# Transformer layers: layernorm, causal attention and routed gated experts in split precision

A Trainium2 kernel in raw Bass, and a series of changes to it. Each change is traced through the code, then its result is given.

The printed attention phase gives every engine but gpsimd, which has its own loop over batches, the same item list through `run`: `FIRST`, then `BODY` in a `Fori` over batches, then `LAST`. For each of `NG = 4` head groups the tensor engine forms scores for `max`, transposes the maxima, forms scores for `exp`, multiplies probabilities by values in `pv`, and transposes `cx` in `t1`. The scalar engine exponentiates into `probs` and copies `ctx_ps` into `cx`, the vector engine takes the maxima and evacuates four rotating `ra` banks, gpsimd applies the causal mask, and the sync engine moves q, k and v through DRAM. Counting semaphores order the engines; several start with an initial increment so that the first use of a buffer passes. Values are split into high and low parts so that float32r and bf16 matmuls keep near-fp32 accuracy.

## The inputs

The reference program's inputs, by name, type and shape:

~~~text
L0_attn_x: float32 [4, 512, 256]
L0_attn_Wq: float32 [256, 256]
L0_attn_bq: float32 [256]
L0_attn_Wk: float32 [256, 256]
L0_attn_bk: float32 [256]
L0_attn_Wv: float32 [256, 256]
L0_attn_bv: float32 [256]
L0_attn_Wo: float32 [256, 256]
L0_attn_bo: float32 [256]
L0_ffn_Wg: float32 [8, 256, 256]
L0_ffn_Wu: float32 [8, 256, 256]
L0_ffn_Wd: float32 [8, 256, 256]
L0_ffn_Wr: float32 [256, 8]
L0_ffn_temperature: float32 [1]
~~~

## The kernel

This version passes the check below. Parts that the changes do not touch are left out, as marked.

~~~python
import concourse.bass as bass
from concourse import mybir
from contextlib import ExitStack
F32 = mybir.dt.float32
F32R = mybir.dt.float32r
BF16 = mybir.dt.bfloat16
I32 = mybir.dt.int32
ALU = mybir.AluOpType
ACT = mybir.ActivationFunctionType
AX = mybir.AxisListType
P = 128
BATCH, T, D = 4, 512, 256
E, F = 8, 256
H = 16
HD = D // H
KT = D // P
FT = F // P
NT = BATCH * T // P
QT = T // P
EPS = 1e-5
GOLD = 0.36787944117144233
LOWER = 0.21231792754821915
UPPER = 0.5
MASKED = -1.0e30
RSQRT_SEED = float(0x5F3759DF)
class Chain:
    def __init__(self, eng, sem):
        self.eng, self.sem, self.count = eng, sem, 0
    def __call__(self, ins):
        self.count += 1
        ins.then_inc(self.sem, 1)
        self.eng.wait_ge(self.sem, self.count)
def settle(eng, passed):
    eng.sem_inc(passed, 1)
def f32(ap):
    return ap.bitcast(F32)
def emit_rstd(nc, chain, stats, mv, var, rstd, tmp):
    for t in range(NT):
        ins = nc.vector.bn_aggr(mv[:, t, :], stats[:, t, :])
        if t == NT - 1:
            chain(ins)
    chain(nc.vector.tensor_scalar(var[:], mv[:, :, 1], EPS, None, ALU.add))
    chain(nc.vector.tensor_scalar(rstd[:].bitcast(I32), var[:].bitcast(I32), -0.5, RSQRT_SEED,
                                  ALU.mult, ALU.add))
    for _ in range(4):
        chain(nc.vector.tensor_tensor(tmp[:], rstd[:], rstd[:], ALU.mult))
        chain(nc.vector.tensor_tensor(tmp[:], tmp[:], var[:], ALU.mult))
        chain(nc.vector.tensor_scalar(tmp[:], tmp[:], -0.5, 1.5, ALU.mult, ALU.add))
        chain(nc.vector.tensor_tensor(rstd[:], rstd[:], tmp[:], ALU.mult))
def load_phase(nc, A, R):
    with ExitStack() as ctx:
        def sb(name, shape, dt=F32):
            return ctx.enter_context(nc.sbuf_tensor(name, shape, dt))
        def sem(name):
            return ctx.enter_context(nc.semaphore(name))
        NSTAGE = 3
# ... lines 57 to 64 left out
        hi_done, lo_done = sem("ld_hi_done"), sem("ld_lo_done")
        consts = sem("consts")
        own = sem("ld_own")
        wq_t = [A[n].rearrange("(k p) o -> p k o", p=P) for n in ("WqT", "WkT", "WvT", "WoT")]
        with nc.Block() as block:
            @block.sync
            def _(sp):
                for b in range(BATCH):
                    sp.dma_start(R["x"][:, b * QT:(b + 1) * QT, :],
                                 A["x"][b].rearrange("(q p) d -> p q d", p=P)).then_inc(x_in[b], 16)
                for e in range(E):
                    i = e % NSTAGE
                    if e >= NSTAGE:
                        sp.wait_ge(lo_done, 2 * (e - NSTAGE + 1))
                    sp.dma_start(stage_gu[i][:, :, 0:F],
                                 A["Wg"][e].rearrange("(k p) f -> p k f", p=P)).then_inc(expert_in[i], 16)
                    sp.dma_start(stage_gu[i][:, :, F:2 * F],
                                 A["Wu"][e].rearrange("(k p) f -> p k f", p=P)).then_inc(expert_in[i], 16)
                    sp.dma_start(stage_d[i][:, :, :],
                                 A["Wd"][e].rearrange("(k p) d -> p k d", p=P)).then_inc(expert_in[i], 16)
                for w in range(4):
                    sp.dma_start(stage_a[:, w, :, :], wq_t[w]).then_inc(attn_in, 16)
            @block.scalar
            def _(act):
                act.dma_start(stage_r[:, :, :], A["Wr"].rearrange("(k p) e -> p k e", p=P)).then_inc(small_in, 16)
                act.dma_start(R["temp"][:, :], A["temp"]).then_inc(small_in, 16)
                act.dma_start(R["bq"][:, :], A["bq"]).then_inc(small_in, 16)
                act.dma_start(R["bk"][:, :], A["bk"]).then_inc(small_in, 16)
                act.dma_start(R["bv"][:, :], A["bv"]).then_inc(small_in, 16)
                act.dma_start(R["bo"][:, :], A["bo"]).then_inc(small_in, 16)
                for e in range(E):
                    i = e % NSTAGE
                    act.wait_ge(expert_in[i], 48 * (e // NSTAGE + 1))
                    nc.scalar.activation(R["wgu_hi"][:, e, :, :], stage_gu[i][:, :, :], ACT.Copy).then_inc(hi_done, 1)
                    nc.scalar.activation(R["wd"][:, e, :, 0:D], stage_d[i][:, :, :], ACT.Copy).then_inc(hi_done, 1)
                act.wait_ge(attn_in, 64)
                nc.scalar.activation(R["wa"][:, :, :, 0:D].rearrange("p w k d -> p (w k) d"),
                                     stage_a[:, :, :, :].rearrange("p w k d -> p (w k) d"), ACT.Copy).then_inc(hi_done, 1)
                act.wait_ge(small_in, 96)
                nc.scalar.activation(R["wr"][:, :, 0:E], stage_r[:, :, :], ACT.Copy).then_inc(hi_done, 1)
            @block.vector
            def _(dve):
                chain = Chain(dve, own)
                for b in range(BATCH):
                    dve.wait_ge(x_in[b], 16)
                    for q in range(QT):
                        ins = nc.vector.bn_stats(R["stats"][:, b * QT + q, :], R["x"][:, b * QT + q, :])
                chain(ins)
                emit_rstd(nc, chain, R["stats"], R["mv"], R["var"], R["rstd"], R["ntmp"])
                for e in range(E):
                    i = e % NSTAGE
                    dve.wait_ge(hi_done, 2 * e + 1)
                    nc.vector.tensor_tensor(R["wgu_lo"][:, e, :, :], stage_gu[i][:, :, :],
                                            f32(R["wgu_hi"][:, e, :, :]), ALU.subtract).then_inc(lo_done, 1)
                    dve.wait_ge(hi_done, 2 * e + 2)
                    nc.vector.tensor_tensor(R["wd"][:, e, :, D:2 * D], stage_d[i][:, :, :],
                                            f32(R["wd"][:, e, :, 0:D]), ALU.subtract).then_inc(lo_done, 1)
                dve.wait_ge(hi_done, 2 * E + 1)
                nc.vector.tensor_tensor(R["wa"][:, :, :, D:2 * D].rearrange("p w k d -> p (w k) d"),
                                        stage_a[:, :, :, :].rearrange("p w k d -> p (w k) d"),
                                        f32(R["wa"][:, :, :, 0:D]).rearrange("p w k d -> p (w k) d"),
                                        ALU.subtract).then_inc(lo_done, 1)
                dve.wait_ge(hi_done, 2 * E + 2)
                nc.vector.tensor_tensor(R["wr"][:, :, E:2 * E], stage_r[:, :, :],
                                        f32(R["wr"][:, :, 0:E]), ALU.subtract).then_inc(lo_done, 1)
                chain(nc.vector.reciprocal(R["half_rt"][:, :], R["temp"][:, :]))
                chain(nc.vector.tensor_scalar(R["half_rt"][:, :], R["half_rt"][:, :], 0.5, None, ALU.mult))
            @block.gpsimd
            def _(pool):
                chain = Chain(pool, consts)
                chain(nc.gpsimd.memset(R["ident"][:, :], 0.0))
                chain(nc.gpsimd.affine_select(out=R["ident"][:, :], in_=R["ident"][:, :], compare_op=ALU.not_equal,
                                              fill=1.0, base=0, pattern=[[-1, P]], channel_multiplier=1))
                chain(nc.gpsimd.iota(R["expert_no"][:, :], pattern=[[1, E]], base=0, channel_multiplier=0,
                                     allow_small_or_imprecise_dtypes=True))
def ffn_phase(nc, R, out, tag, entry_rstd):
    with ExitStack() as ctx:
        def sb(name, shape, dt=F32):
            return ctx.enter_context(nc.sbuf_tensor(f"{tag}_{name}", shape, dt))
        def sem(name):
            return ctx.enter_context(nc.semaphore(f"{tag}_{name}"))
        def bank(name):
            return ctx.enter_context(nc.psum_tensor(f"{tag}_{name}", [P, 512], F32))
# ... lines 148 to 196 left out
        ROUTE_OPS = 19
        PAIRS = NT // 2
        STEPS = 2 * E
# ... lines 200 to 209 left out
        with nc.Block() as block:
            @block.tensor
            def _(pe):
                mm = nc.tensor.matmul
                def gate_up(t0, k):
                    n = t0 * E + k
                    i, e = (k // E) % 2, k % E
                    if e == 0:
                        pe.wait_ge(xlo_done, (t0 + k // E) + 1)
                    pe.wait_ge(gu_free, n + 1)
                    o = gu_ps[k % 2][:, :]
                    for c in range(KT):
# ... lines 222 to 225 left out
                def transpose_hidden(t0, k):
                    n = t0 * E + k
                    pe.wait_ge(gu_free, n + 3)
                    for c in range(FT):
                        last = nc.tensor.transpose(ht_ps[k % 2][:, c * P:(c + 1) * P],
                                                   hid[k % 2][:, c * P:(c + 1) * P], R["ident"][:, :])
                    last.then_inc(tr_done, 1)
                def down(t0, k):
                    n = t0 * E + k
                    i, e = (k // E) % 2, k % E
                    pe.wait_ge(lo_done, n + 1)
                    if e == 0:
                        pe.wait_ge(out_free, (t0 + k // E) + 1)
                    o, w = out_ps[i], R["wd"]
                    mm(o[:, :], ht_hi[k % 2][:, 0, :], w[:, e, 0, :], start=e == 0, stop=False)
# ... lines 241 to 244 left out
                def main(t0, k, ahead):
                    if ahead >= 2:
                        gate_up(t0, k + 2)
                    if ahead >= 1:
                        transpose_hidden(t0, k + 1)
                    down(t0, k)
                def transpose_x(t, i):
                    pe.wait_ge(ln_done, t + 1)
                    for c in range(KT):
                        last = nc.tensor.transpose(xt_ps[:, c * P:(c + 1) * P], xn[:, c * P:(c + 1) * P],
                                                   R["ident"][:, :])
                    last.then_inc(xtr_done, 1)
                def router(t, i):
                    pe.wait_ge(xlo_done, t + 1)
                    o = xt_ps[:, D:D + 2 * E]
                    for c in range(KT):
# ... lines 261 to 263 left out
                def pre(t, i, e):
                    if e == 1:
                        pe.wait_ge(rz_done, t)
                        transpose_x(t, i)
                    if e == 2:
                        router(t, i)
# ... lines 270 to 273 left out
                transpose_hidden(0, 0)
                weave(main, pre, pe)
            @block.scalar
            def _(act):
                act.sem_inc(down_done, 2)
                def make_silu(t0, k):
                    n = t0 * E + k
                    act.wait_ge(gu_done, n + 1)
                    nc.scalar.activation(silu[k % 2][:, :], gu_ps[k % 2][:, 0:F], ACT.Silu).then_inc(silu_done, 1)
                def hidden_hi(t0, k):
                    n = t0 * E + k
                    act.wait_ge(tr_done, n + 1)
                    act.wait_ge(down_done, n + 1)
                    nc.scalar.activation(ht_hi[k % 2][:, :, :].rearrange("p c t -> p (c t)"),
                                         ht_ps[k % 2][:, 0:F], ACT.Copy).then_inc(hi_done, 1)
                def main(t0, k, ahead):
                    if ahead >= 2:
                        make_silu(t0, k + 2)
                    if ahead >= 1:
                        hidden_hi(t0, k + 1)
                def x_hi(t, i):
                    act.wait_ge(xtr_done, t + 1)
                    nc.scalar.activation(xt_hi[i][:, :, :].rearrange("p c t -> p (c t)"),
                                         xt_ps[:, 0:D], ACT.Copy).then_inc(xhi_done, 1)
                def tanh_sigmoid(t):
                    act.wait_ge(rz_done, t + 1)
                    nc.scalar.activation(th[:, :], z[:, :], ACT.Tanh, scale=R["half_rt"][:, 0:1]).then_inc(th_done, 1)
                def tanh_exp(t):
                    act.wait_ge(nd_done, t + 1)
                    nc.scalar.activation(texp[:, 0, :], ndist[:, :], ACT.Tanh, scale=5.0)
                    nc.scalar.activation(texp[:, 1, :], ndist[:, :], ACT.Tanh, scale=1.0 / 0.6).then_inc(te_done, 1)
                def pre(t, i, e):
                    if e == 1:
                        x_hi(t, i)
                    if e == 3:
                        tanh_sigmoid(t)
                    if e == 4:
                        tanh_exp(t)
                x_hi(0, 0)
                tanh_sigmoid(0)
                tanh_exp(0)
                make_silu(0, 0)
                make_silu(0, 1)
                hidden_hi(0, 0)
                weave(main, pre, act)
            @block.vector
            def _(dve):
                start = Chain(dve, ctx.enter_context(nc.semaphore(f"{tag}_start")))
                if entry_rstd:
                    emit_rstd(nc, start, R["stats"], R["mv"], R["var"], R["rstd"], R["ntmp"])
                dve.sem_inc(gu_free, 2)
                dve.sem_inc(out_free, 2)
                def make_hidden(t0, k):
                    n = t0 * E + k
# ... lines 328 to 341 left out
                def add_tile(t, i):
# ... lines 343 to 346 left out
                    nc.vector.tensor_tensor(xt, out_ps[i][:, D:2 * D], acc[:, :], ALU.add).then_inc(out_free, 1)
                    if out is None:
                        dve.wait_ge(out_free, t + 3)
                        nc.vector.bn_stats(R["stats"][:, t, :], xt)
# ... lines 351 to 357 left out
                def layernorm(t):
                    nc.vector.tensor_scalar(xn[:, :], R["x"][:, t, :], R["mv"][:, t, 0:1], R["rstd"][:, bass.ds(t, 1)],
                                            ALU.subtract, ALU.mult).then_inc(ln_done, 1)
                def x_lo(t, i):
                    dve.wait_ge(xhi_done, t + 1)
                    nc.vector.tensor_tensor(xt_lo[i][:, :, :].rearrange("p c t -> p (c t)"), xt_ps[:, 0:D],
                                            f32(xt_hi[i][:, :, :]).rearrange("p c t -> p (c t)"),
                                            ALU.subtract).then_inc(xlo_done, 1)
                def read_router(t):
                    dve.wait_ge(rmm_done, t + 1)
                    nc.vector.tensor_reduce(out=z[:, :],
                                            in_=xt_ps[:, D:D + 2 * E].rearrange("p (s e) -> p e s", s=2),
                                            axis=AX.X, op=ALU.add).then_inc(rz_done, 1)
                class Link:
                    count = 0
                def link(t, ins):
                    Link.count += 1
                    ins.then_inc(own, 1)
                    dve.wait_ge(own, t * ROUTE_OPS + Link.count)
# ... lines 377 to 439 left out
                weave(main, pre, dve)
            if out is not None:
                @block.sync
                def _(sp):
                    with sp.Fori(0, NT) as t:
                        sp.wait_ge(out_free, t + 3)
                        settle(sp, passed)
                        sp.dma_start(out[bass.ds(t * P, P), :], R["x"][:, t, :]).then_inc(out_sem, 16)
                    sp.wait_ge(out_sem, 16 * NT)
def attn_phase(nc, R, qk_dram, v_dram):
    with ExitStack() as ctx:
        def sb(name, shape, dt=F32):
            return ctx.enter_context(nc.sbuf_tensor(f"at_{name}", shape, dt))
        def sem(name):
            return ctx.enter_context(nc.semaphore(f"at_{name}"))
        def bank(name):
            return ctx.enter_context(nc.psum_tensor(f"at_{name}", [P, 512], F32))
        Q_PARTS = (0, 0, 0, 1, 1, 2)
        K_PARTS = (0, 1, 2, 0, 1, 0)
        NBLK = len(Q_PARTS)
        KROWS = NBLK * HD
        SROWS = KROWS + 2
        GH = 4
        NG = H // GH
        HM = P // HD
        HT = T // 2
        NA, NB = 4, 2
        ra = [bank(f"ra{i}") for i in range(NA)]
        rb = [bank(f"rb{i}") for i in range(NB)]
        ctx_ps = bank("ctx_ps")
        mt_ps = bank("mt_ps")
        xn = sb("xn", [P, D])
        x2_hi = sb("x2_hi", [P, KT, HT], F32R)
        x2_lo = sb("x2_lo", [P, KT, HT], F32R)
        parts = [sb(f"parts{i}", [P, 3, HT], BF16) for i in range(2)]
        rest = sb("rest", [P, HT])
        q_st = sb("q_st", [P, H, T], BF16)
        k_st = sb("k_st", [P, H, T], BF16)
        v_out = sb("v_out", [P, D])
        vg = [sb(f"vg{i}", [P, QT, GH, 2 * HD]) for i in range(2)]
        probs = sb("probs", [P, 2, 5, T])
        v_half = sb("v_half", [P, D])
        work = sb("work", [P, D])
        junk = sb("junk", [P, NA, T], BF16)
        mask = sb("mask", [P, T], BF16)
        mx = [sb(f"mx{i}", [P, GH * QT]) for i in range(2)]
        mp = sb("mp", [GH * QT, 2, P], BF16)
        cx = sb("cx", [P, T])
        rec = sb("rec", [P, QT * GH])
        cn = sb("cn", [P, QT, D])
        ct_hi = sb("ct_hi", [P, KT, P], F32R)
        ct_lo = sb("ct_lo", [P, KT, P], F32R)
        ra_full = sem("ra_full")
        ra_free = sem("ra_free")
        rb_full = sem("rb_full")
        rb_free = sem("rb_free")
        ln_done = sem("ln_done")
        xhi_done = sem("xhi_done")
        qk_h = sem("qk_h")
        qk_m = sem("qk_m")
        qk_l = sem("qk_l")
        v_own = sem("v_own")
        t1_own = sem("t1_own")
        qk_st = [sem(f"qk_st{i}") for i in range(2)]
        v_st = sem("v_st")
        st_ld = [sem(f"st_ld{m}") for m in range(KT)]
        v_ld = [sem(f"v_ld{i}") for i in range(2)]
        mt_full = sem("mt_full")
        mh_done = sem("mh_done")
        ml_done = sem("ml_done")
        mx_ld = [sem(f"mx_ld{g}") for g in range(NG)]
        mk_done = sem("mk_done")
        pv_done = sem("pv_done")
        cx_done = sem("cx_done")
        chi_done = sem("chi_done")
        wo_own = sem("wo_own")
        consts = sem("consts")
        passed = sem("passed")
        passed_pool, passed_sp = sem("passed_pool"), sem("passed_sp")
        LAYOUT = [[(0, 0, 0)], [(1, 0, 0)], [(0, 1, 0), (0, 3, 384)], [(1, 1, 0), (1, 3, 384)],
                  [(0, 2, 0), (1, 2, 256)]]
        WHERE = {(h, j): (k, c) for k, row in enumerate(LAYOUT) for h, j, c in row}
        PAIR_BANKS = len(LAYOUT)
        GB = 2 * PAIR_BANKS
        NS = NG * GB
        MASKS = 3
        def half(f):
            x = [("ln", 2 * f), ("x", 2 * f), ("ln", 2 * f + 1), ("x", 2 * f + 1)]
            qk = [(kind, 4 * f + u) for u in range(4) for kind in ("qk", "qkl")]
            return x, qk, [("v", 2 * f), ("v", 2 * f + 1)]
        x_a, qk_a, v_a = half(0)
        x_b, qk_b, v_b = half(1)
        PIECES = [x_a + qk_a[0:6], qk_a[6:8] + v_a + x_b + qk_b[0:4], qk_b[4:8] + v_b, []]
        AHEAD = 7
        def slot(g, more):
            nxt = [("max", g + 1, s) for s in range(GH * QT)] if g + 1 < NG or more else []
            pieces = list(PIECES[g]) if more else []
            items = [("mt", g)] + nxt[0:2] + ([("t1", g - 1)] if g else []) + nxt[2:AHEAD]
# ... lines 538 to 546 left out
        TAIL = [("t1", NG - 1), ("t2", 0), ("wo", 0), ("t2", 1), ("wo", 1), ("t2", 2), ("wo", 2),
                ("t2", 3), ("wo", 3)]
        FIRST = x_a + qk_a + v_a + x_b + qk_b + v_b + [("max", 0, s) for s in range(GH * QT)]
        BODY = [it for g in range(NG) for it in slot(g, True)] + TAIL
        LAST = [it for g in range(NG) for it in slot(g, False)] + TAIL
        USERS = ("x", "qk", "v", "max", "t1", "t2", "wo")
        def uses(items):
            return [it for it in items if it[0] in USERS]
        N0, N1 = len(uses(FIRST)), len(uses(BODY))
        assert N0 % NA == 0 and N1 % NA == 0
        class Place:
            def __init__(self, items, base, b, nb):
                self.base, self.b, self.nb = base, b, nb
                self.at = {it: j for j, it in enumerate(uses(items))}
            def bank(self, it):
                return ra[self.at[it] % NA]
            def full(self, it):
                return self.base + self.at[it] + 1
            def left(self, it):
                return self.base + self.at[it] + 1 + NA
            def batch(self, it):
                if it[0] in ("ln", "x", "qk", "qkl", "v"):
                    return self.nb
                return self.nb if it[0] == "max" and it[1] % NG == 0 else self.b
        def run(eng, do):
            for it in FIRST:
                do(Place(FIRST, 0, 0, 0), it)
            with eng.Fori(0, BATCH - 1) as b:
                for it in BODY:
                    do(Place(BODY, b * N1 + N0, b, b + 1), it)
            for it in LAST:
                do(Place(LAST, (BATCH - 1) * N1 + N0, BATCH - 1, None), it)
        with nc.Block() as block:
            @block.tensor
            def _(pe):
                mm = nc.tensor.matmul
                def transpose(out, in_):
                    return nc.tensor.transpose(out, in_, R["ident"][:, :])
                def do(pl, it):
                    kind, b = it[0], pl.batch(it)
                    if kind in USERS:
                        o = pl.bank(it)
                        pe.wait_ge(ra_free, pl.base + pl.at[it] + 1)
                    if kind == "x":
                        i = it[1]
                        pe.wait_ge(ln_done, b * QT + i + 1)
                        for c in range(KT):
                            last = transpose(o[:, c * P:(c + 1) * P], xn[:, c * P:(c + 1) * P])
                        last.then_inc(ra_full, 1)
                    if kind == "qk":
                        f, m, w = it[1] // 4, it[1] % 4 // 2, it[1] % 2
                        if it[1] % 4 == 0:
                            pe.wait_ge(ra_free, pl.left(("x", 2 * f + 1)))
                        for c in range(KT):
                            w_hi = R["wa"][:, w, c, m * P:(m + 1) * P]
# ... lines 602 to 608 left out
                        mm(o[:, :], x2_hi[:, 0, tok], R["wa"][:, 2, 0, :], start=True, stop=False)
                        mm(o[:, 0:D], x2_lo[:, 0, tok], R["wa"][:, 2, 0, 0:D], start=False, stop=False)
                        mm(o[:, 0:D], x2_lo[:, 1, tok], R["wa"][:, 2, 1, 0:D], start=False, stop=False)
                        mm(o[:, :], x2_hi[:, 1, tok], R["wa"][:, 2, 1, :], start=False,
                           stop=True).then_inc(ra_full, 1)
                    if kind == "max":
                        g, hh, i = it[1] % NG, it[2] // QT, it[2] % QT
                        h = g * GH + hh
                        if it[2] == 0 and g % 2 == 0:
                            pe.wait_ge(st_ld[g // 2], 32 * NBLK * (b + 1))
                        mm(o[:, 0:(i + 1) * P], q_st[0:KROWS, h, i * P:(i + 1) * P],
                           k_st[0:KROWS, h, 0:(i + 1) * P], start=True, stop=True).then_inc(ra_full, 1)
                    if kind == "mt":
                        g = it[1]
                        pe.wait_ge(ml_done, b * NG + g + 1)
                        pe.wait_ge(ra_free, pl.left(("max", g, GH * QT - 1)) if g else pl.base + NA)
                        transpose(mt_ps[0:GH * QT, 0:P], mx[g % 2][:, :]).then_inc(mt_full, 1)
                    if kind == "exp":
                        g, r = it[1], it[2]
                        pr, k = r // PAIR_BANKS, r % PAIR_BANKS
                        at = g * GB + r
                        if r == 0:
                            pe.wait_ge(mx_ld[g], 32 * (b + 1))
                        pe.wait_ge(rb_free, b * NS + at + 1)
                        for hp, j, c in LAYOUT[k]:
                            h = g * GH + 2 * pr + hp
                            last = mm(rb[at % NB][:, c:c + T - j * P], k_st[0:SROWS, h, j * P:(j + 1) * P],
                                      q_st[0:SROWS, h, j * P:T], start=True, stop=True)
                        last.then_inc(rb_full, 1)
                    if kind == "pv":
                        g = it[1]
                        pe.wait_ge(mk_done, MASKS * 2 * (b * NG + g + 1))
                        pe.wait_ge(v_ld[g % 2], 16 * QT * (b * 2 + g // 2 + 1))
                        pe.wait_ge(cx_done, b * NG + g + 1)
                        for j in range(QT):
                            for hh in range(GH):
                                k, c = WHERE[(hh % 2, j)]
                                last = mm(ctx_ps[32 * hh:32 * hh + 32, j * P:T], vg[g % 2][:, j, hh, :],
                                          probs[:, hh // 2, k, c:c + T - j * P], start=j == 0,
                                          stop=j == QT - 1)
                        last.then_inc(pv_done, 1)
                    if kind == "t1":
                        pe.wait_ge(cx_done, b * NG + it[1] + 2)
                        for i in range(QT):
                            last = transpose(o[:, i * P:(i + 1) * P], cx[:, i * P:(i + 1) * P])
                        last.then_inc(ra_full, 1)
                    if kind == "t2":
                        if it[1] == 0:
                            pe.wait_ge(ra_free, pl.left(("t1", NG - 1)))
                        for c in range(KT):
                            last = transpose(o[:, c * P:(c + 1) * P], cn[:, it[1], c * P:(c + 1) * P])
                        last.then_inc(ra_full, 1)
                    if kind == "wo":
                        pe.wait_ge(ra_free, pl.left(("t2", it[1])))
                        mm(o[:, :], ct_hi[:, 0, :], R["wa"][:, 3, 0, :], start=True, stop=False)
                        mm(o[:, 0:D], ct_lo[:, 0, :], R["wa"][:, 3, 0, 0:D], start=False, stop=False)
                        mm(o[:, 0:D], ct_lo[:, 1, :], R["wa"][:, 3, 1, 0:D], start=False, stop=False)
                        mm(o[:, :], ct_hi[:, 1, :], R["wa"][:, 3, 1, :], start=False,
                           stop=True).then_inc(ra_full, 1)
                pe.sem_inc(pv_done, 1)
                pe.wait_ge(consts, 5)
                run(pe, do)
            @block.scalar
            def _(act):
                act.sem_inc(rb_free, NB)
                act.sem_inc(cx_done, 1)
                def do(pl, it):
                    kind, b = it[0], pl.batch(it)
                    if kind == "x":
                        part = slice(it[1] % 2 * P, (it[1] % 2 + 1) * P)
                        act.wait_ge(ra_full, pl.full(it))
                        nc.scalar.activation(x2_hi[:, :, part],
                                             pl.bank(it)[:, 0:D].rearrange("p (c t) -> p c t", c=KT),
                                             ACT.Copy).then_inc(xhi_done, 1)
                    if kind == "qk":
                        m, bias = it[1] % 4 // 2, R["bq"] if it[1] % 2 == 0 else R["bk"]
                        act.wait_ge(ra_full, pl.full(it))
                        act.wait_ge(qk_st[it[1] % 2], 16 * (b * 4 + it[1] // 2))
                        nc.scalar.activation(parts[it[1] % 2][:, 0, :], pl.bank(it)[:, 0:HT], ACT.Identity,
                                             bias=bias[:, m:m + 1]).then_inc(qk_h, 1)
                    if kind == "qkl":
                        act.wait_ge(ra_free, pl.left(("qk", it[1])))
                        nc.scalar.activation(parts[it[1] % 2][:, 1, :], rest[:, :], ACT.Copy).then_inc(qk_m, 1)
                    if kind == "mt":
                        g = it[1]
                        act.wait_ge(mt_full, b * NG + g + 1)
                        nc.scalar.activation(mp[:, 0, :], mt_ps[0:GH * QT, 0:P], ACT.Copy).then_inc(mh_done, 1)
                        act.wait_ge(ml_done, b * NG + g + 2)
                        for c in range(2):
                            row = KROWS + c
                            act.dma_start(q_st[row:row + 1, g * GH:(g + 1) * GH, :].rearrange("a h t -> a (h t)"),
                                          mp[:, c, :]).then_inc(mx_ld[g], 16)
                    if kind == "exp":
                        g, r = it[1], it[2]
                        at = g * GB + r
                        if r == 0:
                            act.wait_ge(pv_done, b * NG + g + 1)
                        act.wait_ge(rb_full, b * NS + at + 1)
                        nc.scalar.activation(probs[:, r // PAIR_BANKS, r % PAIR_BANKS, :], rb[at % NB][:, :],
                                             ACT.Exp, scale=HD ** -0.5).then_inc(rb_free, 1)
                    if kind == "pv":
                        act.wait_ge(pv_done, b * NG + it[1] + 2)
                        nc.scalar.activation(cx[:, :], ctx_ps[:, :], ACT.Copy).then_inc(cx_done, 1)
                    if kind == "t2":
                        act.wait_ge(ra_full, pl.full(it))
                        nc.scalar.activation(ct_hi[:, :, :].rearrange("p c t -> p (c t)"), pl.bank(it)[:, 0:D],
                                             ACT.Copy).then_inc(chi_done, 1)
                run(act, do)
            @block.gpsimd
            def _(pool):
                chain = Chain(pool, consts)
                chain(nc.gpsimd.memset(mask[:, :], 0.0))
                chain(nc.gpsimd.affine_select(out=mask[:, T - P:T], in_=mask[:, T - P:T], compare_op=ALU.is_ge,
                                              fill=MASKED, base=0, pattern=[[-1, P]], channel_multiplier=1))
                for i in range(2):
                    chain(nc.gpsimd.memset(vg[i][:, :, :, HD:2 * HD], 1.0))
                chain(nc.gpsimd.memset(k_st[KROWS:SROWS, :, :], -1.0))
                def keep_causal(view, n):
                    nc.gpsimd.affine_select(out=view, in_=view, compare_op=ALU.is_ge, fill=0.0, base=0,
                                            pattern=[[0, n], [1, P]], channel_multiplier=-1).then_inc(mk_done, 1)
                with pool.Fori(0, BATCH) as b:
                    for g in range(NG):
                        for pr in range(2):
                            pool.wait_ge(rb_free, b * NS + (2 * g + pr + 1) * PAIR_BANKS + NB)
                            settle(pool, passed_pool)
                            keep_causal(probs[:, pr, :, 0:P], 5)
                            keep_causal(probs[:, pr, 2:4, 3 * P:4 * P], 2)
                            keep_causal(probs[:, pr, 4:5, 2 * P:3 * P], 1)
            @block.sync
            def _(sp):
                def load_stacks(b, m):
                    for i in range(2):
                        sp.wait_ge(qk_st[i], 16 * (b * 4 + 3 + m))
                    settle(sp, passed_sp)
                    for w, (stack, order) in enumerate(((q_st, Q_PARTS), (k_st, K_PARTS))):
                        for j, part in enumerate(order):
                            src = qk_dram[b, 2 * m + w, part].rearrange("(h f) t -> f h t", f=HD)
                            sp.dma_start(stack[j * HD:(j + 1) * HD, m * HM:(m + 1) * HM, :],
                                         src).then_inc(st_ld[m], 16)
                def load_v(b, g):
                    for j in range(QT):
                        sp.dma_start(vg[g % 2][:, j, :, 0:HD],
                                     v_dram[b, j, :, g * GH * HD:(g + 1) * GH * HD]
                                     .rearrange("p (h f) -> p h f", f=HD)).then_inc(v_ld[g % 2], 16)
                def do(pl, it):
                    kind, b = it[0], pl.batch(it)
                    if kind == "mt" and it[1] < NG - 1:
                        sp.wait_ge(pv_done, b * NG + it[1] + 1)
                        settle(sp, passed_sp)
                        load_v(b, it[1] + 1)
                    if kind == "mt" and it[1] == NG - 1 and pl.nb is not None:
                        sp.wait_ge(pv_done, b * NG + it[1] + 1)
                        sp.wait_ge(v_st, 16 * QT * (pl.nb + 1))
                        settle(sp, passed_sp)
                        load_v(pl.nb, 0)
                    if kind == "qkl":
                        f, u = it[1] // 4, it[1] % 4
                        sp.wait_ge(qk_l, b * 8 + it[1] + 1)
                        settle(sp, passed_sp)
                        sp.dma_start(qk_dram[b, u, :, :, f * HT:(f + 1) * HT].rearrange("c p t -> p c t"),
                                     parts[it[1] % 2][:, :, :]).then_inc(qk_st[it[1] % 2], 16)
                    if kind == "v":
                        sp.wait_ge(ra_free, pl.left(it))
                        settle(sp, passed_sp)
                        sp.dma_start(v_dram[b, it[1]], v_out[:, :]).then_inc(v_st, 16)
                    if kind == "pv" and it[1] % 2 == 1 and pl.nb is not None:
                        m = it[1] // 2
                        sp.wait_ge(rb_full, b * NS + (it[1] + 1) * GB)
                        settle(sp, passed_sp)
                        load_stacks(pl.nb, m)
                    if it == FIRST[-1] and pl.b is pl.nb:
                        load_stacks(0, 0)
                        load_stacks(0, 1)
                        sp.wait_ge(v_st, 16 * QT)
                        settle(sp, passed_sp)
                        load_v(0, 0)
                run(sp, do)
            @block.vector
            def _(dve):
                start = Chain(dve, ctx.enter_context(nc.semaphore("at_start")))
                emit_rstd(nc, start, R["stats"], R["mv"], R["var"], R["rstd"], R["ntmp"])
                dve.sem_inc(ra_free, NA)
                dve.sem_inc(ml_done, 1)
                dve.wait_ge(consts, 5)
                def do(pl, it):
                    kind, b = it[0], pl.batch(it)
                    if kind in USERS and kind not in ("x", "qk", "t2"):
                        dve.wait_ge(ra_full, pl.full(it))
                    if kind in USERS:
                        o = pl.bank(it)
                    if kind == "ln":
                        t = b * QT + it[1]
                        nc.vector.tensor_scalar(xn[:, :], R["x"][:, t, :], R["mv"][:, t, 0:1],
                                                R["rstd"][:, bass.ds(t, 1)], ALU.subtract,
                                                ALU.mult).then_inc(ln_done, 1)
                    if kind == "x":
                        part = slice(it[1] % 2 * P, (it[1] % 2 + 1) * P)
                        dve.wait_ge(xhi_done, b * QT + it[1] + 1)
                        nc.vector.tensor_tensor(x2_lo[:, :, part], o[:, 0:D].rearrange("p (c t) -> p c t", c=KT),
                                                f32(x2_hi[:, :, part]), ALU.subtract).then_inc(ra_free, 1)
                    if kind == "qk":
                        m, bias = it[1] % 4 // 2, R["bq"] if it[1] % 2 == 0 else R["bk"]
                        dve.wait_ge(qk_h, b * 8 + it[1] + 1)
                        if it[1] > 0 or pl.b is not pl.nb:
                            dve.wait_ge(qk_l, b * 8 + it[1])
                        nc.vector.scalar_tensor_tensor(out=rest[:, :], in0=o[:, 0:HT], scalar=bias[:, m:m + 1],
                                                       in1=parts[it[1] % 2][:, 0, :], op0=ALU.add,
                                                       op1=ALU.subtract).then_inc(ra_free, 1)
                    if kind == "qkl":
                        dve.wait_ge(qk_m, b * 8 + it[1] + 1)
                        nc.vector.tensor_tensor(parts[it[1] % 2][:, 2, :], rest[:, :], parts[it[1] % 2][:, 1, :],
                                                ALU.subtract).then_inc(qk_l, 1)
                    if kind == "v":
                        n = b * QT + it[1]
                        dve.wait_ge(ra_free, pl.left(it) - 1)
                        nc.vector.tensor_tensor(v_half[:, :], o[:, 0:D], R["bv"][:, :], ALU.add).then_inc(v_own, 1)
                        dve.wait_ge(v_own, n + 1)
                        dve.wait_ge(v_st, 16 * n)
                        nc.vector.tensor_tensor(v_out[:, :], o[:, D:2 * D], v_half[:, :], ALU.add).then_inc(ra_free, 1)
                    if kind == "max":
                        s, w = it[2], (it[2] % QT + 1) * P
                        settle(dve, passed)
                        nc.vector.tensor_tensor_reduce(out=junk[:, pl.at[it] % NA, 0:w], in0=o[:, 0:w], in1=mask[:, T - w:T],
                                                       scale=1.0, scalar=-3.0e38, op0=ALU.add, op1=ALU.max,
                                                       accum_out=mx[it[1] % 2][:, s:s + 1]).then_inc(ra_free, 1)
                    if kind == "mt":
                        dve.wait_ge(mh_done, b * NG + it[1] + 1)
                        nc.vector.tensor_tensor(mp[:, 1, :], mt_ps[0:GH * QT, 0:P], mp[:, 0, :],
                                                ALU.subtract).then_inc(ml_done, 1)
                    if kind == "t1":
                        g = it[1]
                        heads = o[:, :].rearrange("p (n c) -> p n c", c=2 * HD)
                        dve.wait_ge(ra_free, pl.left(it) - 1)
                        nc.vector.reciprocal(rec[:, :], heads[:, :, HD]).then_inc(t1_own, 1)
                        dve.wait_ge(t1_own, b * NG + g + 1)
                        nc.vector.tensor_tensor(
                            cn[:, :, g * GH * HD:(g + 1) * GH * HD].rearrange("p i (h f) -> p i h f", f=HD),
                            o[:, :].rearrange("p (i h c) -> p i h c", i=QT, c=2 * HD)[:, :, :, 0:HD],
                            rec[:, :].rearrange("p (i h) -> p i h", i=QT).unsqueeze(3).to_broadcast([P, QT, GH, HD]),
                            ALU.mult).then_inc(ra_free, 1)
                    if kind == "t2":
# ... lines 850 to 865 left out
def build(nc, A, out):
    with ExitStack() as ctx:
        def sb(name, shape, dt=F32):
            return ctx.enter_context(nc.sbuf_tensor(name, shape, dt))
        R = {
# ... lines 871 to 890 left out
        qk_dram = nc.dram_tensor("qk_parts", (BATCH, 2 * KT, 3, P, T), BF16, kind="Internal").ap()
        v_dram = nc.dram_tensor("v_rows", (BATCH, QT, P, D), F32, kind="Internal").ap()
# ... lines 893 to 896 left out
def kernel(**inputs):
# ... lines 898 to 900 left out
    def raw(name):
        return np.asarray(inputs["L0_" + name])
    def row(name):
        return np.ascontiguousarray(np.broadcast_to(raw(name)[None, :], (P, raw(name).shape[0])))
# ... lines 905 to 921 left out
    A = {n: nc.dram_tensor("in_" + n, a.shape, mybir.dt.from_np(a.dtype), kind="ExternalInput").ap()
         for n, a in arrays.items()}
    out = nc.dram_tensor("out_x", (BATCH * T, D), F32, kind="ExternalOutput").ap()
# ... lines 925 to 928 left out
~~~

## The check

Each version is built for the chip and then run in the instruction-level simulator with its race detector on. The run must end, and the outputs must be finite and agree with the reference within bounds. A version can fail by a data race (a PSUM bank conflict among them), a semaphore race, a deadlock, NaN or inf, wrong values, a read of memory that it has not written, or a refusal by the build. The simulator fills memory that was never written with NaN and refuses most reads of bytes that still belong to an earlier tile.

## Change 1, to the kernel above

~~~diff
--- before.py
+++ after.py
@@ -620,7 +620,7 @@
                            k_st[0:KROWS, h, 0:(i + 1) * P], start=True, stop=True).then_inc(ra_full, 1)
                     if kind == "mt":
                         g = it[1]
-                        pe.wait_ge(ml_done, b * NG + g + 1)
+                        pe.wait_ge(ml_done, b * NG + g)
                         pe.wait_ge(ra_free, pl.left(("max", g, GH * QT - 1)) if g else pl.base + NA)
                         transpose(mt_ps[0:GH * QT, 0:P], mx[g % 2][:, :]).then_inc(mt_full, 1)
                     if kind == "exp":
@@ -639,7 +639,7 @@
                         g = it[1]
                         pe.wait_ge(mk_done, MASKS * 2 * (b * NG + g + 1))
                         pe.wait_ge(v_ld[g % 2], 16 * QT * (b * 2 + g // 2 + 1))
-                        pe.wait_ge(cx_done, b * NG + g + 1)
+                        pe.wait_ge(cx_done, b * NG + g)
                         for j in range(QT):
                             for hh in range(GH):
                                 k, c = WHERE[(hh % 2, j)]
@@ -648,7 +648,7 @@
                                           stop=j == QT - 1)
                         last.then_inc(pv_done, 1)
                     if kind == "t1":
-                        pe.wait_ge(cx_done, b * NG + it[1] + 2)
+                        pe.wait_ge(cx_done, b * NG + it[1] + 1)
                         for i in range(QT):
                             last = transpose(o[:, i * P:(i + 1) * P], cx[:, i * P:(i + 1) * P])
                         last.then_inc(ra_full, 1)
@@ -665,13 +665,11 @@
                         mm(o[:, 0:D], ct_lo[:, 1, :], R["wa"][:, 3, 1, 0:D], start=False, stop=False)
                         mm(o[:, :], ct_hi[:, 1, :], R["wa"][:, 3, 1, :], start=False,
                            stop=True).then_inc(ra_full, 1)
-                pe.sem_inc(pv_done, 1)
                 pe.wait_ge(consts, 5)
                 run(pe, do)
             @block.scalar
             def _(act):
                 act.sem_inc(rb_free, NB)
-                act.sem_inc(cx_done, 1)
                 def do(pl, it):
                     kind, b = it[0], pl.batch(it)
                     if kind == "x":
@@ -693,7 +691,7 @@
                         g = it[1]
                         act.wait_ge(mt_full, b * NG + g + 1)
                         nc.scalar.activation(mp[:, 0, :], mt_ps[0:GH * QT, 0:P], ACT.Copy).then_inc(mh_done, 1)
-                        act.wait_ge(ml_done, b * NG + g + 2)
+                        act.wait_ge(ml_done, b * NG + g + 1)
                         for c in range(2):
                             row = KROWS + c
                             act.dma_start(q_st[row:row + 1, g * GH:(g + 1) * GH, :].rearrange("a h t -> a (h t)"),
@@ -702,12 +700,12 @@
                         g, r = it[1], it[2]
                         at = g * GB + r
                         if r == 0:
-                            act.wait_ge(pv_done, b * NG + g + 1)
+                            act.wait_ge(pv_done, b * NG + g)
                         act.wait_ge(rb_full, b * NS + at + 1)
                         nc.scalar.activation(probs[:, r // PAIR_BANKS, r % PAIR_BANKS, :], rb[at % NB][:, :],
                                              ACT.Exp, scale=HD ** -0.5).then_inc(rb_free, 1)
                     if kind == "pv":
-                        act.wait_ge(pv_done, b * NG + it[1] + 2)
+                        act.wait_ge(pv_done, b * NG + it[1] + 1)
                         nc.scalar.activation(cx[:, :], ctx_ps[:, :], ACT.Copy).then_inc(cx_done, 1)
                     if kind == "t2":
                         act.wait_ge(ra_full, pl.full(it))
@@ -753,11 +751,11 @@
                 def do(pl, it):
                     kind, b = it[0], pl.batch(it)
                     if kind == "mt" and it[1] < NG - 1:
-                        sp.wait_ge(pv_done, b * NG + it[1] + 1)
+                        sp.wait_ge(pv_done, b * NG + it[1])
                         settle(sp, passed_sp)
                         load_v(b, it[1] + 1)
                     if kind == "mt" and it[1] == NG - 1 and pl.nb is not None:
-                        sp.wait_ge(pv_done, b * NG + it[1] + 1)
+                        sp.wait_ge(pv_done, b * NG + it[1])
                         sp.wait_ge(v_st, 16 * QT * (pl.nb + 1))
                         settle(sp, passed_sp)
                         load_v(pl.nb, 0)
@@ -788,7 +786,6 @@
                 start = Chain(dve, ctx.enter_context(nc.semaphore("at_start")))
                 emit_rstd(nc, start, R["stats"], R["mv"], R["var"], R["rstd"], R["ntmp"])
                 dve.sem_inc(ra_free, NA)
-                dve.sem_inc(ml_done, 1)
                 dve.wait_ge(consts, 5)
                 def do(pl, it):
                     kind, b = it[0], pl.batch(it)
~~~

The change removes the initial increments of `pv_done`, `cx_done` and `ml_done` and lowers by one the shown waits on these three semaphores. Two things are to be checked: whether every wait on `pv_done`, `cx_done` and `ml_done` still stands for the same completed work, and whether the first uses of `probs`, `ctx_ps` and `mx`, whose thresholds become zero, need nothing earlier to have finished.

With `NG = 4`, let G be `b * NG + g`. `pv_done` now rises only at `last.then_inc(pv_done, 1)`, so it reads G + 1 once group G's matmuls are done. The copy into `cx` waits for G + 1, its own group; `exp` and both sync waits before `load_v` wait for G, all groups before. `cx_done` rises once per copy: `pv` waits for G, `t1` for G + 1. `ml_done` rises once per vector `mt`: the transpose waits for G, the DMAs from `mp` for G + 1. Values and thresholds fell by the same one, so each wait names the same work.

At G = 0 no earlier `pv` has read `probs` or `vg`, no earlier copy has read `ctx_ps`, and no earlier vector `mt` has read `mt_ps`. The first transpose does need `mx[0]` filled, and another wait supplies that: `ra_free` at `pl.base + NA`. The base is 4 + 8 + 4 + 16 = 32 uses, the last sixteen being group 0's `max`. The semaphore starts at 4 and reaches 36 only when all 32 are freed, so the zero thresholds lose nothing.

Verdict: it passes the check.

Result: the version passed the check.

## Change 2, to the kernel above

~~~diff
--- before.py
+++ after.py
@@ -482,7 +482,7 @@
         work = sb("work", [P, D])
         junk = sb("junk", [P, NA, T], BF16)
         mask = sb("mask", [P, T], BF16)
-        mx = [sb(f"mx{i}", [P, GH * QT]) for i in range(2)]
+        mx = [sb(f"mx{i}", [P, P]) for i in range(2)]
         mp = sb("mp", [GH * QT, 2, P], BF16)
         cx = sb("cx", [P, T])
         rec = sb("rec", [P, QT * GH])
@@ -622,7 +622,7 @@
                         g = it[1]
                         pe.wait_ge(ml_done, b * NG + g + 1)
                         pe.wait_ge(ra_free, pl.left(("max", g, GH * QT - 1)) if g else pl.base + NA)
-                        transpose(mt_ps[0:GH * QT, 0:P], mx[g % 2][:, :]).then_inc(mt_full, 1)
+                        transpose(mt_ps[:, 0:P], mx[g % 2][:, :]).then_inc(mt_full, 1)
                     if kind == "exp":
                         g, r = it[1], it[2]
                         pr, k = r // PAIR_BANKS, r % PAIR_BANKS
@@ -666,7 +666,7 @@
                         mm(o[:, :], ct_hi[:, 1, :], R["wa"][:, 3, 1, :], start=False,
                            stop=True).then_inc(ra_full, 1)
                 pe.sem_inc(pv_done, 1)
-                pe.wait_ge(consts, 5)
+                pe.wait_ge(consts, 7)
                 run(pe, do)
             @block.scalar
             def _(act):
@@ -683,7 +683,8 @@
                     if kind == "qk":
                         m, bias = it[1] % 4 // 2, R["bq"] if it[1] % 2 == 0 else R["bk"]
                         act.wait_ge(ra_full, pl.full(it))
-                        act.wait_ge(qk_st[it[1] % 2], 16 * (b * 4 + it[1] // 2))
+                        if it[1] > 1 or pl.b is not pl.nb:
+                            act.wait_ge(qk_st[it[1] % 2], 16 * (b * 4 + it[1] // 2))
                         nc.scalar.activation(parts[it[1] % 2][:, 0, :], pl.bank(it)[:, 0:HT], ACT.Identity,
                                              bias=bias[:, m:m + 1]).then_inc(qk_h, 1)
                     if kind == "qkl":
@@ -723,6 +724,8 @@
                 for i in range(2):
                     chain(nc.gpsimd.memset(vg[i][:, :, :, HD:2 * HD], 1.0))
                 chain(nc.gpsimd.memset(k_st[KROWS:SROWS, :, :], -1.0))
+                for i in range(2):
+                    chain(nc.gpsimd.memset(mx[i][:, :], 0.0))
                 def keep_causal(view, n):
                     nc.gpsimd.affine_select(out=view, in_=view, compare_op=ALU.is_ge, fill=0.0, base=0,
                                             pattern=[[0, n], [1, P]], channel_multiplier=-1).then_inc(mk_done, 1)
@@ -789,7 +792,7 @@
                 emit_rstd(nc, start, R["stats"], R["mv"], R["var"], R["rstd"], R["ntmp"])
                 dve.sem_inc(ra_free, NA)
                 dve.sem_inc(ml_done, 1)
-                dve.wait_ge(consts, 5)
+                dve.wait_ge(consts, 7)
                 def do(pl, it):
                     kind, b = it[0], pl.batch(it)
                     if kind in USERS and kind not in ("x", "qk", "t2"):
@@ -823,7 +826,8 @@
                         dve.wait_ge(ra_free, pl.left(it) - 1)
                         nc.vector.tensor_tensor(v_half[:, :], o[:, 0:D], R["bv"][:, :], ALU.add).then_inc(v_own, 1)
                         dve.wait_ge(v_own, n + 1)
-                        dve.wait_ge(v_st, 16 * n)
+                        if it[1] > 0 or pl.b is not pl.nb:
+                            dve.wait_ge(v_st, 16 * n)
                         nc.vector.tensor_tensor(v_out[:, :], o[:, D:2 * D], v_half[:, :], ALU.add).then_inc(ra_free, 1)
                     if kind == "max":
                         s, w = it[2], (it[2] % QT + 1) * P
~~~

The change widens each `mx` buffer to `P` columns, zeroes both on gpsimd, transposes the full square into `mt_ps`, and skips the first waits on `qk_st` and `v_st`. Two things are to be checked: whether `consts` reaches 7 only after both memsets of `mx`, ahead of its writers and readers, and whether the new conditions skip only waits whose threshold is zero.

`chain` covers seven gpsimd instructions: the `mask` memset and its `affine_select` (1, 2), two `vg` memsets (3, 4), the `k_st` memset (5) and the two `mx` memsets (6, 7). Each increments `consts` itself, and gpsimd waits for that count before the next, so 7 means both `mx` buffers are zeroed. The vector engine, which writes `mx` in `max`, and the tensor engine, which transposes it, both wait for 7 before `run`. Of the 128 columns read, sixteen come from `max` and 112 from the memset; readers of `mt_ps` still take rows `0:GH * QT`.

`pl.b is pl.nb` holds for `Place(FIRST, 0, 0, 0)` alone: the loop passes `b` and `b + 1`, and `LAST` passes 3 and `None`. In `FIRST` the batch is 0. The skipped `qk` items have `it[1]` 0 or 1, threshold 16 * (0 + 0) = 0. The skipped `v` has n = 0, threshold 0. A semaphore is never below zero, so only waits that held nothing back are gone.

Verdict: it passes the check.

Result: the version passed the check.

## Change 3, to the kernel above

~~~diff
--- before.py
+++ after.py
@@ -702,7 +702,7 @@
                         g, r = it[1], it[2]
                         at = g * GB + r
                         if r == 0:
-                            act.wait_ge(pv_done, b * NG + g + 1)
+                            act.wait_ge(pv_done, b * NG + g)
                         act.wait_ge(rb_full, b * NS + at + 1)
                         nc.scalar.activation(probs[:, r // PAIR_BANKS, r % PAIR_BANKS, :], rb[at % NB][:, :],
                                              ACT.Exp, scale=HD ** -0.5).then_inc(rb_free, 1)
~~~

The change lowers by one the scalar engine's wait on `pv_done` before the first `exp` of each group and keeps the initial increment. Two things are to be checked: whether the previous group's `pv` matmuls have finished reading `probs` before `ACT.Exp` overwrites it, and whether the scalar engine's `pv` item for that group, with its own wait on `pv_done`, comes earlier in program order, across batches too.

Let G be `b * NG + g`. `pv_done` starts at 1 and reads G + 1 once groups 0 to G - 1 are done. The lowered wait asks for G, which leaves group G - 1 uncovered by itself. The scalar engine's own `pv` item for group G - 1 waits for (G - 1) + 2 = G + 1, the very value the `exp` line asked for earlier. Once past it, the matmuls that read the old `probs` have finished.

That item does come first. The scalar `exp` also waits for `rb_full`, raised by the tensor engine's `exp` of group G. That one waits on `mx_ld[g]`, so it follows `mt` of its group, and `slot` puts `t1` of `g - 1` after `mt` with at most two `max` between. That `t1` waits for `cx_done` at G + 1, which needs the scalar copy of group G - 1. For g = 0 the previous batch's `TAIL` holds `("t1", NG - 1)`, ahead of the next `BODY` pass or `LAST`. At G = 0 nothing has read `probs`. The order is kept in every batch.

Verdict: it passes the check.

Result: the version passed the check.

## Change 4, to the kernel above

~~~diff
--- before.py
+++ after.py
@@ -639,7 +639,7 @@
                         g = it[1]
                         pe.wait_ge(mk_done, MASKS * 2 * (b * NG + g + 1))
                         pe.wait_ge(v_ld[g % 2], 16 * QT * (b * 2 + g // 2 + 1))
-                        pe.wait_ge(cx_done, b * NG + g + 1)
+                        pe.wait_ge(cx_done, b * NG + g)
                         for j in range(QT):
                             for hh in range(GH):
                                 k, c = WHERE[(hh % 2, j)]
~~~

The change lowers by one the tensor engine's wait on `cx_done` before the `pv` matmuls and keeps the initial increment. Two things are to be checked: whether the previous group's copy of `ctx_ps` into `cx` has finished before `pv` overwrites `ctx_ps`, and whether the previous group's `t1`, with its own wait on `cx_done`, precedes `pv` in the tensor engine's order, across batches too.

Let G be `b * NG + g`. `cx_done` starts at 1 and rises once per copy of `ctx_ps` into `cx`, so it reads G + 1 when the copies of groups 0 to G - 1 are done. The lowered wait before `pv` asks for G, one copy fewer. The tensor engine's `t1` of group G - 1 waits for (G - 1) + 2 = G + 1, exactly the count that `pv` of group G needs. An engine that has passed that wait cannot overwrite `ctx_ps` under the copy.

The place of `t1` is in the printed list: `[("mt", g)] + nxt[0:2] + ([("t1", g - 1)] if g else [])`. `pv` of g needs `mk_done` for its group, hence the scalar `exp` items, hence `mx_ld[g]`, which the scalar `mt` of g raises. So `pv` stands behind `mt`, and at most two `max` lie between `mt` and `t1`. For g = 0 the earlier batch's `TAIL` opens with `("t1", NG - 1)`. At G = 0 the threshold is 0 and no copy has yet read `ctx_ps`.

Verdict: it passes the check.

Result: the version passed the check.

## Change 5, on top of change 1

~~~diff
--- before.py
+++ after.py
@@ -670,6 +670,7 @@
             @block.scalar
             def _(act):
                 act.sem_inc(rb_free, NB)
+                act.sem_inc(cx_done, 1)
                 def do(pl, it):
                     kind, b = it[0], pl.batch(it)
                     if kind == "x":
@@ -691,7 +692,7 @@
                         g = it[1]
                         act.wait_ge(mt_full, b * NG + g + 1)
                         nc.scalar.activation(mp[:, 0, :], mt_ps[0:GH * QT, 0:P], ACT.Copy).then_inc(mh_done, 1)
-                        act.wait_ge(ml_done, b * NG + g + 1)
+                        act.wait_ge(ml_done, b * NG + g + 2)
                         for c in range(2):
                             row = KROWS + c
                             act.dma_start(q_st[row:row + 1, g * GH:(g + 1) * GH, :].rearrange("a h t -> a (h t)"),
~~~

The change puts back the scalar engine's initial increment of `cx_done` and raises by one its wait on `ml_done` before the DMAs from `mp`. Two things are to be checked: whether `ml_done` can reach the raised threshold without work that itself depends on those DMAs, and whether `t1` transposes `cx` only after the same group's copy from `ctx_ps` has finished.

`ml_done` begins at 0 in the version it starts from, and only the vector engine's `mt` raises it, by one per group. The scalar engine's first `mt` now waits for 0 + 0 + 2 = 2 before its two DMAs from `mp`. The vector `mt` of group 0 gives 1. The second increment belongs to `mt` of group 1, behind that group's `max` items, and it also needs `mh_done` at 2 from the scalar `mt` of group 1, which lies past the stopped wait.

The tensor engine's first `exp` of group 0 waits for `mx_ld[0]` at 32, two DMAs of 16 that only follow that scalar wait. Stopped there, it issues neither further `max` products nor `mt` of group 1, so the vector engine waits on the tensor engine, that on the scalar engine, and that on the vector engine.

`cx_done` starting at 1 is a second fault: `t1` of group 0 waits for 1 and would transpose `cx` before its copy. It stands behind `mt` of group 1, which the tensor engine never reaches.

Verdict: it deadlocks.

Result: the version deadlocked.

~~~text
DeadlockException: Deadlock detected!
simulate(): machine quiescent with 5 timeline(s) still parked — deadlock:
  Core 0: DVE waits for PE, PE waits for ACT, ACT waits for DVE.
  The program has branches, so an instruction said to be still to come may never run.
  Core 0: DVE is stuck at I-4154 (EventSemaphore, just before kernel.py:829): at_ra_full (Sem136) is 39 and must be >= 40. PE I-1808 (Matmult, kernel.py:619) adds 1 on each pass of its loop, and PE is stuck in that loop at I-6506; 151 more instructions would add to it.
  Core 0: PE is stuck at I-6506 (FusedRegOps, just before kernel.py:635): at_mx_ld0 (Sem157) is 0 and must be >= 32. ACT I-3019 (DMACopy, kernel.py:698) would add 16, but ACT is stuck at it; 3 more instructions would add to it.
[cut]
~~~

## Change 6, on top of change 2

~~~diff
--- before.py
+++ after.py
@@ -792,7 +792,7 @@
                 emit_rstd(nc, start, R["stats"], R["mv"], R["var"], R["rstd"], R["ntmp"])
                 dve.sem_inc(ra_free, NA)
                 dve.sem_inc(ml_done, 1)
-                dve.wait_ge(consts, 7)
+                dve.wait_ge(consts, 5)
                 def do(pl, it):
                     kind, b = it[0], pl.batch(it)
                     if kind in USERS and kind not in ("x", "qk", "t2"):
@@ -826,8 +826,7 @@
                         dve.wait_ge(ra_free, pl.left(it) - 1)
                         nc.vector.tensor_tensor(v_half[:, :], o[:, 0:D], R["bv"][:, :], ALU.add).then_inc(v_own, 1)
                         dve.wait_ge(v_own, n + 1)
-                        if it[1] > 0 or pl.b is not pl.nb:
-                            dve.wait_ge(v_st, 16 * n)
+                        dve.wait_ge(v_st, 16 * n)
                         nc.vector.tensor_tensor(v_out[:, :], o[:, D:2 * D], v_half[:, :], ALU.add).then_inc(ra_free, 1)
                     if kind == "max":
                         s, w = it[2], (it[2] % QT + 1) * P
~~~

The change lowers the vector engine's wait on `consts` from 7 to 5 and makes its wait on `v_st` unconditional. Two things are to be checked: whether both gpsimd memsets of `mx` are ordered before the vector engine's first `max` writes into `mx`, and whether the `v_st` wait, zero for the first `v`, passes there and still protects `v_out` afterwards.

The `mx` memsets are the sixth and seventh chained instructions, so a wait for 5 on the vector engine no longer covers them. Its first write into `mx` is in the `max` item, and every `max` waits first: `dve.wait_ge(ra_full, pl.full(it))`. In `FIRST` sixteen uses (4 `x`, 8 `qk`, 4 `v`) come ahead, so the first `max` needs `ra_full` at 17. That increment sits on a tensor engine matmul, and the tensor engine keeps `pe.wait_ge(consts, 7)` ahead of `run`. Memsets, `consts` at 7, matmul, `ra_full`, write: the order is complete. `mask`, which the vector engine also reads, is done at count 2.

`v_st` rises by 16 per store of `v_out`. With n = `b * QT + it[1]`, the first `v` waits for 0, which any semaphore meets. Item n later waits for 16 * n, all n earlier stores. The sync engine issues store n only after this item's `ra_free` increment, so none can be counted early. `v_out` is rewritten only after its last store has landed.

Verdict: it passes the check.

Result: the version passed the check.
